# A change to a kernel

A Trainium2 kernel in raw Bass. Each change is traced through the code before it is run; then its result is given, and at the end why.

## The inputs

From the reference program:

~~~python
kernel_name = 'mk_conv_seq_d4_conv_nhwc512_r4_fe2bd6'
~~~

The reference program's inputs, by name, type and shape:

~~~text
x: float32 [8, 16, 16, 128]
L0_conv_Wq: float32 [128, 16]
L0_conv_bq: float32 [16]
L0_conv_Wk: float32 [128, 16]
L0_conv_bk: float32 [16]
L0_conv_Wv: float32 [128, 128]
L0_conv_bv: float32 [128]
L0_conv_gamma: float32 [1]
L1_conv_w1: float32 [2, 8, 16, 16]
L1_conv_b1: float32 [2, 8, 16]
L1_conv_w2: float32 [2, 8, 16, 16]
L1_conv_b2: float32 [2, 8, 16]
L2_conv_Wq: float32 [128, 16]
L2_conv_bq: float32 [16]
L2_conv_Wk: float32 [128, 16]
L2_conv_bk: float32 [16]
L2_conv_Wv: float32 [128, 128]
L2_conv_bv: float32 [128]
L2_conv_gamma: float32 [1]
L3_conv_gn_gamma: float32 [128]
L3_conv_gn_beta: float32 [128]
L3_conv_wq: float32 [128, 128]
L3_conv_bq: float32 [128]
L3_conv_wk: float32 [128, 128]
L3_conv_bk: float32 [128]
L3_conv_wv: float32 [128, 128]
L3_conv_bv: float32 [128]
L3_conv_wo: float32 [128, 128]
L3_conv_bo: float32 [128]
~~~

## The kernel

This version passes the check below. Parts that the changes do not touch are left out, as marked.

~~~python
from collections import namedtuple
from contextlib import ExitStack
import numpy as np
import concourse.bass as bass
from concourse import mybir
BATCH, HEIGHT, WIDTH, C = 8, 16, 16, 128
TOKENS = HEIGHT * WIDTH
TILE = 128
TILES = TOKENS // TILE
LAYERS = 4
MIXER, NORMED = 1, 3
CQ = C // 8
CV = C + 1
BLOCKS, BS = 8, 16
GROUPS = 32
SHRINK = 0.01
WARM_UP = 3
EPS = 1e-6
SCALE3 = 1.0 / float(np.sqrt(np.float32(C)))
FMAX = 3.0e38
ROWS = [[0, 8, 1, 2, 3, 13, 14, 15], [4, 5, 6, 7, 9, 10, 11, 12]]
XT_LOADS = [(0, 1), (1, 2), (2, 4), (4, BATCH)]
X_LOADS = [(0, 2), (2, BATCH)]
FIXED = 4
HALF = (TILE // 2 + FIXED // 2, TILE // 2)
SUMS = sum(HALF)
FREQ = 2 * SUMS
def frequency_orders():
    pairs, backward = [], []
    for rows in ROWS:
        fixed, first, second = [], [], []
        for h in rows:
            for v in range(WIDTH):
                partner = (-h % HEIGHT, -v % WIDTH)
                if partner == (h, v):
                    fixed.append((h, v))
                elif partner not in first:
                    first.append((h, v))
                    second.append(partner)
# ... lines 40 to 46 left out
    def cas(a, n):
        t = 2.0 * np.pi * ((a % n) / n)
        return np.cos(t) + np.sin(t)
# ... lines 50 to 55 left out
        def table(order):
            return np.array([[cas(w * v, WIDTH) if h == g else 0.0 for g, v in order]
                             for h, w in tokens])
# ... lines 59 to 63 left out
    return {
        "ident": eye, "cas": cas(np.outer(c, c), C), "forward": np.hstack(forward),
        "backward": np.hstack(backward), "mask": mask, "half_average": half_average,
    }
CONSTANTS = ["cas", "forward", "backward", "mask", "half_average"]
CONSTANT_WIDTHS = [C, FREQ, TILES * TILE, C, C]
Job = namedtuple("Job", "layer image")
JOBS = [Job(layer, image) for layer in range(LAYERS) for image in range(BATCH)]
JOBS.insert(NORMED * BATCH, None)
SLOTS = len(JOBS) + 1
LAST = JOBS[-1]
def job_at(slot, back):
    return JOBS[slot - back] if 0 <= slot - back < len(JOBS) else None
def attends(job):
    return job is not None and job.layer != MIXER
def mixes(job):
    return job is not None and job.layer == MIXER
def scales(job):
    return attends(job) and job.layer > MIXER
def is_plain(job):
    return attends(job) and job.layer != NORMED
def by_age(now, plain, normed):
    if is_plain(job_at(now, plain)):
        return job_at(now, plain)
    last = job_at(now, normed)
    return last if last is not None and last.layer == NORMED else None
def plain_pair(job):
    return is_plain(job) and job.image % PAIR == 0
def nth(job):
    before = job.layer - (job.layer > MIXER)
    return (0 if mixes(job) else before * BATCH) + job.image + 1
PREPARED = {5: ["mixer0", "mixer1"], 7: ["mixer2", "mixer3"], 19: ["weights3", "values3"],
            21: ["bias3"]}
PAIR = 2
def completed_pair(job):
    if job is None or job.layer != NORMED - 1 or job.image % PAIR != PAIR - 1:
        return None
    return job.image // PAIR
HC = C // 2
HC = C // 2
GROUP = 32
GROUPED = C // GROUP
COLUMNS = ["b1k", "b1n", "b2k", "b2n", "gn_gamma", "gn_beta", "bq3", "bv3",
           "gamma0", "gamma2", "bq0", "bk0", "bq2", "bk2"]
def prepared_until(slot):
    return sum(len(names) for now, names in PREPARED.items() if now <= slot)
def build(nc, x_rows_d, x_t_d, ident_columns_d, constants_d, plain_d, values0_d, values_d,
          blocks_d, layer3_d, out):
    fp32 = mybir.dt.float32
    ALU = mybir.AluOpType
    ACT = mybir.ActivationFunctionType
    ctx = ExitStack()
    with ctx:
        def sb(name, shape):
            return ctx.enter_context(nc.sbuf_tensor(name, shape, fp32))
        def sem(name):
            return ctx.enter_context(nc.semaphore(name))
        ident_columns = sb("ident_columns", [C, C + len(COLUMNS)])
        ident = ident_columns[:, 0:C]
        column = {n: ident_columns[:, C + k:C + k + 1] for k, n in enumerate(COLUMNS)}
        constants = sb("constants", [C, sum(CONSTANT_WIDTHS)])
        at, views = 0, {}
        for name, width in zip(CONSTANTS, CONSTANT_WIDTHS):
            views[name] = constants[:, at:at + width]
            at += width
        plain = sb("plain", [C, 2, 2, GROUP])
        values0 = sb("values0", [C, 2 * C])
        values = sb("values", [C, 3 * C])
        blocks = sb("blocks", [C, 2, 3, BS])
        layer3 = sb("layer3", [C, 4 * C + 1])
# ... lines 134 to 182 left out
        banks = ctx.enter_context(nc.psum_tensor("banks", [128, 8, 512], fp32))
        def half(job):
            return job.image % 2
        QUARTER_BANKS = [0, 1, 6, 7]
        def energy_bank(job):
            return banks[:, half(job), :]
        def energy_quarter(job, group):
            at = half(job) * TILE
            return banks[:, QUARTER_BANKS[group], at:at + TILE]
        def energy_pair(job, tile):
            at, column_at = QUARTER_BANKS[2 * tile], half(job) * TILE
            return banks[:, at:at + 2, column_at:column_at + TILE]
        u_bank, z_bank = banks[:, 2, 0:TOKENS], banks[:, 2, 0:FREQ]
        qk_bank = banks[:, 2, :].rearrange("p (w i t) -> p w i t", w=2, i=PAIR)
        value_bank, w_bank = banks[:, 3, 0:TILES * CV], banks[:, 3, 0:FREQ]
        plain_value_bank = banks[:, 3, :].rearrange("p (i t c) -> p i t c", i=PAIR, t=TILES)
        mixed_bank, probs_t_bank = banks[:, 4, 0:TOKENS], banks[:, 5, :]
        def prepared_strip(k):
            return banks[:, 2, k * TOKENS:k * TOKENS + C + 3]
        def mean_bank(pair):
            return banks[:, 3 if pair < 2 else 6, 0:PAIR]
        def variance_bank(pair):
            return banks[:, 2 if pair == 0 else 7, 0:PAIR]
        def g_bank(job):
            return banks[:, 7 if job.image == 0 else 4, 0:TOKENS]
        def y_bank(job):
            return banks[:, half(job), 0:TOKENS]
        def result_bank(job):
            return banks[:, 4 if job.image >= BATCH - PAIR else 6 + half(job), :]
        next_to_last_turned_bank, next_to_last_mixed_bank = banks[:, 6, :], banks[:, 3, 0:TOKENS]
        def last_turned_bank(tile):
            return banks[:, 5 if tile else 7, 0:TOKENS].rearrange("p (m t) -> p m t", m=TILES)
        def last_mixed_bank(tile):
            return banks[:, 0 if tile else 2, 0:TILE]
        ident_loaded = sem("ident_loaded")
        plain_loaded = sem("plain_loaded")
        values0_loaded = sem("values0_loaded")
        values_loaded = sem("values_loaded")
        blocks_loaded = sem("blocks_loaded")
        constants_loaded = sem("constants_loaded")
        layer3_loaded = sem("layer3_loaded")
        xt_loaded = [sem(f"xt_loaded{k}") for k in range(len(XT_LOADS))]
        x_loaded = [sem(f"x_loaded{k}") for k in range(len(X_LOADS))]
        stored = sem("stored")
        next_to_last_copied, next_to_last_mixed = sem("next_to_last_copied"), sem(
            "next_to_last_mixed")
        last_scaled, last_turned_psum = sem("last_scaled"), sem("last_turned_psum")
        last_turned_ready, last_mixed = sem("last_turned_ready"), sem("last_mixed")
        last_done = sem("last_done")
        warm_up_ready = sem("warm_up_ready")
        strip_psum, strip_taken = sem("strip_psum"), sem("strip_taken")
        weights_ready = {n: sem(f"weights_ready{n}") for n in (0, 2, 3)}
        weights_parts = {0: 2, 2: 2, 3: 5}
        rows3_ready = sem("rows3_ready")
        halves_made = sem("halves_made")
        diagonal_ready = sem("diagonal_ready")
        mixer_ready = sem("mixer_ready")
        pool_constants = sem("pool_constants")
        u_psum, u_ready = sem("u_psum"), sem("u_ready")
        v_psum, v_ready = sem("v_psum"), sem("v_ready")
        energy_psum, negated_ready = sem("energy_psum"), sem("negated_ready")
        probs_ready, inverse_ready = sem("probs_ready"), sem("inverse_ready")
        scaled_ready = sem("scaled_ready")
        probs_t_psum, probs_t_ready = sem("probs_t_psum"), sem("probs_t_ready")
        mixed_psum = sem("mixed_psum")
        layer_done = {n: sem(f"layer_done{n}") for n in range(LAYERS)}
        z_psum, z_ready = sem("z_psum"), sem("z_ready")
# ... lines 250 to 260 left out
        def channels_first(job):
            if job.layer == 0:
                return xt_in[:, job.image, :]
            if job.layer == NORMED:
                return normed[:, job.image % 4, :]
            return stream[:, job.image, :]
        def wait_channels_first(engine, job):
            if job.layer == 0:
                engine.wait_ge(xt_loaded[[e > job.image for _, e in XT_LOADS].index(True)], 16)
            elif job.layer == NORMED:
                engine.wait_ge(normed_ready, job.image + 1)
            else:
                engine.wait_ge(layer_done[MIXER], job.image + 1)
        def strided(t, start, step, length):
            at = t[:, start:start + 1]
            return bass.AP(at.tensor, at.offset, [list(at.ap[0]), [step, 2], [1, length]])
        def flat(t):
            return t.rearrange("p t k -> p (t k)")
        def halves(columns):
            return columns.rearrange("p (a b) -> p a b", a=2)
        block = ctx.enter_context(nc.Block())
        def load_xt(engine, k):
            begin, end = XT_LOADS[k]
            engine.dma_start(flat(xt_in[:, begin:end]),
                             x_t_d[:, begin * TOKENS:end * TOKENS]).then_inc(xt_loaded[k], 16)
        def load_x(engine, k):
            begin, end = X_LOADS[k]
            at = TILES * C
            engine.dma_start(rows[:, begin:end].rearrange("p b t c -> p (b t c)"),
                             x_rows_d[:, begin * at:end * at]).then_inc(x_loaded[k], 16)
        def store(engine, i, at, tokens):
            engine.dma_start(out[:, i, at:at + tokens],
                             stream[:, i, at:at + tokens]).then_inc(stored, 16)
        @block.sync
        def _(sp):
            sp.dma_start(plain[:, :, :, :], plain_d).then_inc(plain_loaded, 16)
            for k in range(len(XT_LOADS)):
                load_xt(sp, k)
            sp.dma_start(blocks[:, :, :, :], blocks_d).then_inc(blocks_loaded, 16)
            sp.dma_start(constants[:, :], constants_d).then_inc(constants_loaded, 16)
            for i in range(BATCH - 1):
                sp.wait_ge(layer_done[NORMED], i + 1)
                store(sp, i, 0, TOKENS)
            sp.wait_ge(last_done, 1)
            store(sp, BATCH - 1, 0, TILE)
            sp.wait_ge(stored, (BATCH + 1) * 16)
        @block.gpsimd
        def _(pool):
            def attention_rows():
                pool.wait_ge(ident_loaded, 16)
                for row, name in ((bq3_rows, "bq3"), (bv3_rows, "bv3")):
                    pool.tensor_copy(row[:, :], column[name].to_broadcast([C, C])).then_inc(
                        rows3_ready, 1)
            def mixer_matrices():
                pool.wait_ge(blocks_loaded, 16)
                pool.tensor_tensor(sum_dif[:, 0], blocks[:, 0, 1:3], blocks[:, 1, 1:3],
                                   ALU.add).then_inc(halves_made, 1)
                pool.tensor_tensor(sum_dif[:, 1], blocks[:, 0, 1:3], blocks[:, 1, 1:3],
                                   ALU.subtract).then_inc(halves_made, 1)
                pool.wait_ge(halves_made, 2)
                pool.tensor_scalar(half_sum[:, :, :, :], sum_dif[:, :, :, :], 0.5, None,
                                   ALU.mult).then_inc(halves_made, 1)
                pool.wait_ge(halves_made, 3)
                pool.wait_ge(constants_loaded, 16)
                mask = views["mask"].rearrange("p (k o) -> p k o", k=BLOCKS)
                for part in range(2):
                    for which in range(3):
# ... lines 328 to 335 left out
            def scale_probs(job):
                at = job.image % 4
                for tile in range(TILES):
                    pool.wait_ge(inverse_ready, (nth(job) - 1) * TILES + tile + 1)
                    pool.tensor_tensor(probs[:, half(job), tile, :], probs[:, half(job), tile, :],
                                       inverse[:, at, tile:tile + 1].to_broadcast([TILE, TOKENS]),
                                       ALU.mult).then_inc(scaled_ready, 1)
            def channel_spreads(pair):
# ... lines 344 to 346 left out
                pool.tensor_tensor(
                    deviation[:, this], stats[:, this, :, 1],
                    group_mean[:, this].unsqueeze(2).to_broadcast([C, PAIR, 2]),
                    ALU.subtract).then_inc(spread_steps, 1)
                pool.tensor_scalar(inner[:, this], stats[:, this, :, 2], 2.0 / TOKENS, None,
                                   ALU.mult).then_inc(spread_steps, 1)
                pool.wait_ge(spread_steps, steps + 1)
# ... lines 354 to 390 left out
            def normalize(job):
                i = job.image
                pool.wait_ge(scale_steps, (i // PAIR + 1) * 4)
                if i >= 4:
                    pool.wait_ge(energy_psum, nth(job) - 4)
                pool.tensor_scalar(normed[:, i % 4, :], stream[:, i, :], gn_scale[:, i:i + 1],
                                   gn_shift[:, i:i + 1], ALU.mult, ALU.add).then_inc(
                                       normed_ready, 1)
            def slot(now):
                this, ahead, weighed = job_at(now, 0), job_at(now, -1), by_age(now, 2, 1)
                scale_pair = completed_pair(job_at(now, 6))
                spread_pair = completed_pair(job_at(now, 5))
                if ahead is not None and ahead.layer == NORMED:
                    normalize(ahead)
                if spread_pair is not None:
                    channel_spreads(spread_pair)
                if scale_pair is not None:
                    norm_scales(scale_pair)
                if scales(weighed) and weighed != LAST:
                    scale_probs(weighed)
                if mixes(this):
                    activate_other(this)
            pool.memset(minus_half[:, :], -0.5).then_inc(pool_constants, 1)
            attention_rows()
            mixer_matrices()
            pool.wait_ge(pool_constants, 1)
            for now in range(SLOTS):
                slot(now)
        @block.tensor
        def _(pe):
            def small_products(b, wq_t, bk_wk_t, bq, bq_rows):
                bk, wk_t = bk_wk_t[:, 0:1], bk_wk_t[:, 1:C + 1]
                nc.tensor.matmul(b[:, 0:C + 1], wq_t, bk_wk_t, start=True, stop=True)
                nc.tensor.matmul(b[:, C + 1:C + 2], wk_t, bq, start=True, stop=True)
                return nc.tensor.matmul(b[:, C + 2:C + 3], bq_rows, bk, start=True, stop=True)
            def prepare(name, k):
                b = prepared_strip(k)
                wv_t, wo = layer3[:, 2 * C + 1:3 * C + 1], layer3[:, 3 * C + 1:4 * C + 1]
                cas = views["cas"]
                a2, a2_t, b2_t = diagonal[:, 0, 1], diagonal[:, 0, 2], diagonal[:, 1, 2]
                if name == "weights3":
                    pe.wait_ge(layer3_loaded, 16)
                    pe.wait_ge(ident_loaded, 16)
                    pe.wait_ge(rows3_ready, 2)
                    mm = small_products(b, layer3[:, 0:C], layer3[:, C:2 * C + 1], column["bq3"],
                                        bq3_rows[:, :])
                elif name == "values3":
                    mm = nc.tensor.matmul(b[:, 0:C], wv_t, wo, start=True, stop=True)
                elif name == "bias3":
                    mm = nc.tensor.matmul(b[:, 0:C], bv3_rows[:, :], wo, start=True, stop=True)
                elif name == "mixer0":
                    pe.wait_ge(diagonal_ready, 7)
                    mm = nc.tensor.matmul(b[:, 0:C], cas, diagonal[:, 0, 0], start=True, stop=True)
                elif name == "mixer1":
                    mm = nc.tensor.matmul(b[:, 0:C], cas, diagonal[:, 1, 0], start=True, stop=True)
                elif name == "mixer2":
                    mm = nc.tensor.matmul(b[:, 0:C], a2_t, i_plus_b[:, :], start=True, stop=True)
                else:
                    nc.tensor.matmul(b[:, 0:C], b2_t, i_plus_b[:, :], start=True, stop=False)
                    nc.tensor.matmul(b[:, 0:C], ident, a2, start=False, stop=True)
                    mm = nc.tensor.matmul(b[:, C:C + 1], i_plus_b[:, :], column["b2k"],
                                          start=True, stop=True)
                mm.then_inc(strip_psum, 1)
            def project_u(job):
                wait_channels_first(pe, job)
                pe.wait_ge(u_ready, nth(job) - 1)
                if job.image == 0:
                    pe.wait_ge(group_var_ready, 1)
                    pe.wait_ge(weights_ready[NORMED], 1)
                nc.tensor.matmul(u_bank, uw[:, 0:C], channels_first(job), start=True,
                                 stop=True).then_inc(u_psum, 1)
            def project_pair(job, now):
                if prepared_until(now):
                    pe.wait_ge(strip_taken, prepared_until(now))
                if job == Job(MIXER + 1, 0):
                    pe.wait_ge(z_ready, BATCH)
                elif job.image > 0:
                    pe.wait_ge(u_ready, nth(job) - 1)
                for i in range(PAIR):
                    wait_channels_first(pe, Job(job.layer, job.image + i))
                    source = channels_first(Job(job.layer, job.image + i))
                    for which in range(2):
                        for group in range(GROUPED):
                            tile = group % TILES if which else group // TILES
                            at = group * GROUP
                            mm = nc.tensor.matmul(
                                qk_bank[at:at + GROUP, which, i],
                                plain[:, job.layer // 2, which],
                                source[:, tile * TILE:(tile + 1) * TILE], start=True, stop=True)
                mm.then_inc(u_psum, PAIR)
            def project_v(job):
                if job.image == 0:
                    pe.wait_ge(group_mean_ready, 2)
                    pe.wait_ge(weights_ready[NORMED], 5)
                pe.wait_ge(v_ready, nth(job) - 1)
                for tile in range(TILES):
                    mm = nc.tensor.matmul(value_bank[:, tile * CV:(tile + 1) * CV],
                                          channels_first(job)[:, tile * TILE:(tile + 1) * TILE],
                                          vw[NORMED][:, :], start=True, stop=True)
                mm.then_inc(v_psum, 1)
            def values_of_pair(job):
                if job.image == 0:
                    pe.wait_ge(weights_ready[job.layer], 2)
                if job == Job(MIXER + 1, 0):
                    pe.wait_ge(first_ready, BATCH)
                elif job.image > 0:
                    pe.wait_ge(v_ready, nth(job) - 1)
                if job == Job(NORMED - 1, BATCH - PAIR):
                    pe.wait_ge(group_mean_ready, 1)
                for i in range(PAIR):
                    source = channels_first(Job(job.layer, job.image + i))
                    for tile in range(TILES):
                        mm = nc.tensor.matmul(plain_value_bank[:, i, tile],
                                              source[:, tile * TILE:(tile + 1) * TILE],
                                              vw[job.layer][:, 0:C], start=True, stop=True)
                mm.then_inc(v_psum, PAIR)
            def energies(job):
                pe.wait_ge(u_ready, nth(job))
                if job.image == 0:
                    pe.wait_ge(negated_ready, (nth(job) - 1) * TILES)
                for tile in range(TILES):
                    mm = nc.tensor.matmul(
                        energy_bank(job)[:, tile * TOKENS:(tile + 1) * TOKENS],
                        u[:, half(job), tile, :], channels_first(job), start=True, stop=True)
                mm.then_inc(energy_psum, 1)
# ... lines 516 to 545 left out
            def mix_values(job):
                pe.wait_ge(probs_t_ready, nth(job))
                pe.wait_ge(v_ready, nth(job))
                n, i = job
                if i > 0:
                    pe.wait_ge(layer_done[n], i)
                elif n == NORMED:
                    pe.wait_ge(layer_done[n - 1], BATCH)
                elif n == MIXER + 1:
                    pe.wait_ge(layer_done[MIXER], BATCH)
                values_of = v[:, i]
                if n == 0:
                    for tile in range(TILES):
                        for m in range(TILES):
                            mm = nc.tensor.matmul(
                                mixed_bank[:, tile * C:(tile + 1) * C],
                                probs_t[:, half(job), m, tile * TILE:(tile + 1) * TILE],
                                values_of[:, m, 0:C], start=(m == 0), stop=(m == TILES - 1))
                else:
                    for m in range(TILES):
                        mm = nc.tensor.matmul(mixed_bank, values_of[:, m, 0:C],
                                              probs_t[:, half(job), m, :],
                                              start=(m == 0), stop=(m == TILES - 1))
                mm.then_inc(mixed_psum, 1)
            def transpose_last(tile):
                if tile > 0:
                    pe.wait_ge(probs_t_ready, nth(LAST) - 2)
                pe.wait_ge(last_scaled, tile + 1)
                for m in range(TILES):
                    mm = nc.tensor.transpose(
                        last_turned_bank(tile)[:, m],
                        probs[:, half(LAST), tile, m * TILE:(m + 1) * TILE], ident)
                mm.then_inc(last_turned_psum, 1)
# ... lines 579 to 590 left out
            def mix_next_to_last():
                job = JOBS[-2]
                pe.wait_ge(next_to_last_copied, 1)
                pe.wait_ge(v_ready, nth(LAST))
                for m in range(TILES):
                    mm = nc.tensor.matmul(next_to_last_mixed_bank, v[:, job.image, m, 0:C],
                                          probs_t[:, half(job), m, :],
                                          start=(m == 0), stop=(m == TILES - 1))
                mm.then_inc(next_to_last_mixed, 1)
            def mix_last(tile):
                pe.wait_ge(last_turned_ready, tile + 1)
                pe.wait_ge(u_ready, nth(LAST))
                pe.wait_ge(v_ready, nth(LAST))
                for m in range(TILES):
                    mm = nc.tensor.matmul(
                        last_mixed_bank(tile), v[:, LAST.image, m, 0:C],
                        probs_t[:, half(LAST), m, tile * TILE:(tile + 1) * TILE],
                        start=(m == 0), stop=(m == TILES - 1))
                mm.then_inc(last_mixed, 1)
# ... lines 610 to 626 left out
            def first_product(job):
                i = job.image
                pe.wait_ge(z_ready, i + 1)
                if i == 0:
                    pe.wait_ge(mixer_ready, 2)
                    pe.wait_ge(v_ready, BATCH)
                else:
# ... lines 634 to 639 left out
            def second_product(job):
                i = job.image
                pe.wait_ge(act_ready, (i + 1) * 2)
                pe.wait_ge(other_act_ready, (i + 1) * 2)
                if i == 0:
                    pe.wait_ge(mixer_ready, 6)
                if i < 2:
                    pe.wait_ge(negated_ready, BATCH * TILES)
                else:
                    pe.wait_ge(y_ready, i - 1)
                skip = FIXED // 2
                for tile, (at, step) in enumerate(((0, SUMS + skip), (HALF[0], SUMS))):
                    for side in range(2):
                        o = y_bank(job)[side * HC:(side + 1) * HC, tile * TILE:(tile + 1) * TILE]
                        mm = nc.tensor.matmul(
                            halves(o), second[:, side],
                            strided(hidden[:, half(job), side], at, step, TILE // 2),
                            start=True, stop=True)
                mm.then_inc(y_psum, 1)
            def backward_channels(job):
                i = job.image
                pe.wait_ge(y_ready, i + 1)
                if i == 0:
                    pe.wait_ge(negated_ready, BATCH * TILES)
                elif i == 1:
                    pe.wait_ge(layer_done[0], BATCH)
                else:
                    pe.wait_ge(g_ready, i)
                if i == BATCH - 1:
                    pe.wait_ge(layer_done[MIXER], i)
                for tile in range(TILES):
                    mm = nc.tensor.matmul(g_bank(job)[:, tile * C:(tile + 1) * C],
                                          y[:, half(job), tile * TILE:(tile + 1) * TILE],
                                          views["cas"], start=True, stop=True)
                mm.then_inc(g_psum, 1)
# ... lines 675 to 687 left out
            def backward_tokens(job):
                i = job.image
                pe.wait_ge(g_ready, i + 1)
                for tile in range(TILES):
                    mm = nc.tensor.matmul(result_bank(job)[:, tile * TILE:(tile + 1) * TILE],
                                          g[:, half(job), tile, :],
                                          views["backward"][:, tile * TILE:(tile + 1) * TILE],
                                          start=True, stop=True)
                mm.then_inc(back_psum, 1)
            def group_means(pair):
                pe.wait_ge(mean_sum_ready, pair + 1)
                if pair < 2:
                    pe.wait_ge(v_ready, (BATCH + BATCH - PAIR) + pair * PAIR)
                elif pair > 2:
                    pe.wait_ge(group_mean_ready, pair)
                nc.tensor.matmul(mean_bank(pair), views["half_average"],
                                 mean_sum[:, pair * PAIR:(pair + 1) * PAIR],
                                 start=True, stop=True).then_inc(group_mean_psum, 1)
            def group_variances(pair):
                pe.wait_ge(spread_ready, pair + 1)
                if pair == 0:
                    pe.wait_ge(u_ready, 2 * BATCH)
                else:
                    pe.wait_ge(negated_ready, 2 * BATCH * TILES)
                    pe.wait_ge(group_var_ready, pair)
                nc.tensor.matmul(variance_bank(pair), views["half_average"],
                                 spread[:, pair * PAIR:(pair + 1) * PAIR],
                                 start=True, stop=True).then_inc(variance_psum, 1)
            def slot(now):
                this, back1, back2, back3 = (job_at(now, k) for k in range(4))
                mean_pair, variance_pair = (completed_pair(job_at(now, k)) for k in (5, 6))
                if plain_pair(back2):
                    energies_of_pair(back2)
                if mixes(this):
                    forward_tokens(this)
                if attends(back1) and not is_plain(back1) and back1 != LAST:
                    energies(back1)
                if plain_pair(this):
                    project_pair(this, now)
                if attends(this) and not is_plain(this):
                    project_u(this)
                if plain_pair(back1):
                    values_of_pair(back1)
                if mean_pair is not None:
                    group_means(mean_pair)
                if variance_pair is not None:
                    group_variances(variance_pair)
                if now in PREPARED:
                    pe.wait_ge(u_ready, nth(this))
                    for k, name in enumerate(PREPARED[now]):
                        prepare(name, k)
                if mixes(back2) and by_age(now, 4, 3):
                    second_product(back2)
                if by_age(now, 4, 3):
                    mix_values(by_age(now, 4, 3))
                if mixes(back3):
                    backward_channels(back3)
                if mixes(back2) and not by_age(now, 4, 3):
                    second_product(back2)
                if mixes(this):
                    first_product(this)
                if attends(this) and not is_plain(this):
                    project_v(this)
                if this == LAST:
                    energies(this)
                if mixes(back3):
                    turn(back3)
                    backward_tokens(back3)
                if by_age(now, 3, 2):
                    transpose_probs(by_age(now, 3, 2))
            pe.wait_ge(warm_up_ready, 1)
            for _ in range(WARM_UP):
                nc.tensor.matmul(banks[:, 0, 0:TOKENS], warm_up[:, 0:C], warm_up[:, :],
                                 start=True, stop=True)
            pe.wait_ge(plain_loaded, 16)
            for now in range(len(JOBS)):
                slot(now)
            transpose_next_to_last()
            mix_values(JOBS[-3])
            mix_next_to_last()
            for tile in range(TILES):
                transpose_last(tile)
            for tile in range(TILES):
                mix_last(tile)
        @block.scalar
        def _(act):
            def move_u(job):
                act.wait_ge(u_psum, nth(job))
                nc.scalar.activation(flat(u[:, half(job)]), u_bank, ACT.Identity,
                                     bias=uw[:, C:C + 1]).then_inc(u_ready, 1)
            def move_pair(job):
                act.wait_ge(u_psum, nth(job) + PAIR - 1)
                for which, name in enumerate(("bq", "bk")):
                    move = nc.scalar.activation(
                        qk[:, job.image // PAIR % 2, which], qk_bank[:, which], ACT.Identity,
                        bias=column[f"{name}{job.layer}"])
                move.then_inc(u_ready, PAIR)
            def exponents(job):
                for tile in range(TILES):
                    act.wait_ge(negated_ready, (nth(job) - 1) * TILES + tile + 1)
                    if tile == 0 and nth(job) > 2:
                        act.wait_ge(inverse_ready, (nth(job) - 2) * TILES)
                    nc.scalar.activation(probs[:, half(job), tile, :], negated[:, half(job), tile, :],
                                         ACT.Exp, bias=lowest[:, half(job), tile:tile + 1],
                                         scale=-1.0,
                                         accum_out=total[:, half(job), tile:tile + 1]).then_inc(
                                             probs_ready, 1)
            def move_probs(job):
                act.wait_ge(probs_t_psum, nth(job))
                nc.scalar.activation(flat(probs_t[:, half(job)]), probs_t_bank,
                                     ACT.Copy).then_inc(probs_t_ready, 1)
            def move_z(job):
                act.wait_ge(z_psum, job.image + 1)
                nc.scalar.activation(z[:, half(job)], z_bank, ACT.Copy).then_inc(z_ready, 1)
            def move_of_sums(job):
                act.wait_ge(w_psum, job.image + 1)
                nc.scalar.activation(of_sums[:, half(job)], w_bank[:, 0:SUMS],
                                     ACT.Copy).then_inc(of_sums_ready, 1)
            def shrink_top(job):
                act.wait_ge(y_psum, job.image + 1)
                nc.scalar.activation(y_top[:, half(job)], y_bank(job), ACT.Relu,
                                     bias=y_bias[:, 0:1]).then_inc(y_top_ready, 1)
            def move_g(job):
                act.wait_ge(g_psum, job.image + 1)
                nc.scalar.activation(flat(g[:, half(job)]), g_bank(job),
                                     ACT.Copy).then_inc(g_ready, 1)
            def move_turned(job):
                act.wait_ge(back_psum, job.image + 1)
                nc.scalar.activation(turned[:, half(job)], result_bank(job)[:, TOKENS:2 * TOKENS],
                                     ACT.Copy).then_inc(turned_ready, 1)
            def slot(now):
                this, back1, back2, back3 = (job_at(now, k) for k in range(4))
                if by_age(now, 4, 3):
                    move_probs(by_age(now, 4, 3))
                if mixes(this):
                    move_z(this)
                if mixes(back3):
                    move_g(back3)
                if attends(this) and not is_plain(this):
                    move_u(this)
                if by_age(now, 2, 1):
                    exponents(by_age(now, 2, 1))
                if plain_pair(this):
                    move_pair(this)
                if mixes(back2):
                    shrink_top(back2)
                if mixes(this):
                    move_of_sums(this)
                if mixes(back3):
                    move_turned(back3)
            act.dma_start(ident_columns[:, :], ident_columns_d).then_inc(ident_loaded, 16)
            act.wait_ge(warm_up_ready, 1)
            nc.scalar.activation(act_warm[:, :], warm_up[:, 0:1], ACT.Exp)
            act.dma_start(values0[:, :], values0_d).then_inc(values0_loaded, 16)
            act.wait_ge(ident_loaded, 16)
            for now in range(SLOTS):
                slot(now)
                if now == 0:
                    load_x(act, 0)
                    act.dma_start(values[:, :], values_d).then_inc(values_loaded, 16)
                    load_x(act, 1)
                if now == 3:
                    act.dma_start(layer3[:, :], layer3_d).then_inc(layer3_loaded, 16)
            for tile in range(TILES):
                act.wait_ge(last_turned_psum, tile + 1)
                nc.scalar.activation(probs_t[:, half(LAST), :, tile * TILE:(tile + 1) * TILE],
                                     last_turned_bank(tile), ACT.Copy).then_inc(
                                         last_turned_ready, 1)
            act.wait_ge(last_done, 2)
            store(act, BATCH - 1, TILE, TILE)
        @block.vector
        def _(dve):
            def attention_weights(b):
                nc.vector.tensor_scalar(uw[:, :], b[:, 1:C + 2], -SCALE3, None,
                                        ALU.mult).then_inc(weights_ready[3], 1)
                nc.vector.tensor_scalar(vw[3][:, C:CV], b[:, 0:1], SCALE3, None,
                                        ALU.mult).then_inc(weights_ready[3], 1)
                nc.vector.tensor_scalar(vb[3][:, C:CV], b[:, C + 2:C + 3], SCALE3, None,
                                        ALU.mult).then_inc(weights_ready[3], 1)
            def gated_values(n):
                loaded = values0 if n == 0 else values
                gamma = column["gamma0" if n == 0 else "gamma2"]
                dve.wait_ge(values0_loaded if n == 0 else values_loaded, 16)
                nc.vector.tensor_scalar(vw[n][:, 0:C], loaded[:, 0:C], gamma, None,
                                        ALU.mult).then_inc(weights_ready[n], 1)
                nc.vector.tensor_scalar(vb[n][:, 0:C], loaded[:, C:2 * C], gamma,
                                        None, ALU.mult).then_inc(weights_ready[n], 1)
            def take_prepared(name, k, made):
                dve.wait_ge(strip_psum, made)
                b = prepared_strip(k)
                if name == "weights3":
                    attention_weights(b)
                elif name == "values3":
                    nc.vector.tensor_copy(vw[3][:, 0:C], b[:, 0:C]).then_inc(weights_ready[3], 1)
                elif name == "bias3":
                    dve.wait_ge(values_loaded, 16)
                    nc.vector.tensor_tensor(vb[3][:, 0:C], b[:, 0:C], values[:, 2 * C:3 * C],
                                            ALU.add).then_inc(weights_ready[3], 1)
                else:
                    k = int(name[-1])
                    if k < 2:
                        nc.vector.tensor_copy(mixer[:, k], b[:, 0:C]).then_inc(mixer_ready, 1)
                    else:
                        at = (k - 2) * HC
                        nc.vector.tensor_copy(second[at:at + HC, 0], b[0:HC, 0:HC])
                        nc.vector.tensor_copy(second[at:at + HC, 1], b[HC:C, HC:C]).then_inc(
                            mixer_ready, 1)
                if name == "mixer3":
                    for k, sign in ((0, -1.0), (1, 1.0)):
                        nc.vector.tensor_scalar(y_bias[:, k:k + 1], b[:, C:C + 1], column["b2n"],
                                                sign * SHRINK, ALU.add, ALU.add).then_inc(
                                                    mixer_ready, 1)
                made = {"weights3": (weights_ready[3], 3), "values3": (weights_ready[3], 4),
                        "bias3": (weights_ready[3], 5), "mixer3": (mixer_ready, 6)}
                ready, count = made.get(name, (mixer_ready, int(name[-1]) + 1))
                dve.wait_ge(ready, count)
                nc.vector.sem_inc(strip_taken, 1)
            def move_v(job):
                if job.image == 0:
                    dve.wait_ge(weights_ready[NORMED], 5)
                dve.wait_ge(v_psum, nth(job))
                nc.vector.tensor_tensor(
                    v[:, job.image], value_bank.rearrange("p (t k) -> p t k", t=TILES),
                    vb[NORMED][:, :].unsqueeze(1).to_broadcast([TILE, TILES, CV]),
                    ALU.add).then_inc(v_ready, 1)
            def move_pair_of_v(job):
                i = job.image
                if i == 0:
                    dve.wait_ge(weights_ready[job.layer], 2)
                dve.wait_ge(v_psum, nth(job) + PAIR - 1)
                nc.vector.tensor_tensor(
                    v[:, i:i + PAIR, :, 0:C].rearrange("p i t c -> p (i t) c"),
                    plain_value_bank.rearrange("p i t c -> p (i t) c"),
                    vb[job.layer][:, 0:C].unsqueeze(1).to_broadcast([TILE, PAIR * TILES, C]),
                    ALU.add).then_inc(v_ready, PAIR)
            def negate_energies(job):
                if job.layer == NORMED:
                    dve.wait_ge(v_ready, nth(job))
                dve.wait_ge(energy_psum, nth(job) + (PAIR - 1 if plain_pair(job) else 0))
                for tile in range(TILES):
                    if is_plain(job):
                        nc.vector.tensor_scalar(
                            negated[:, half(job), tile, :].rearrange("p (t k) -> p t k", t=TILES),
                            energy_pair(job, tile), -1.0, FMAX, ALU.mult, ALU.min,
                            accum_out=lowest[:, half(job), tile:tile + 1]).then_inc(
# ... lines 933 to 939 left out
            def invert_total(job, tile):
                dve.wait_ge(probs_ready, (nth(job) - 1) * TILES + tile + 1)
                nc.vector.reciprocal(inverse[:, job.image % 4, tile:tile + 1],
                                     total[:, half(job), tile:tile + 1]).then_inc(
                                         inverse_ready, 1)
            def add_residual(job):
# ... lines 946 to 956 left out
                else:
                    if n == NORMED:
                        dve.wait_ge(normed_ready, i + 1)
                    add = nc.vector.tensor_tensor(stream[:, i, :], mixed_bank,
                                                  stream[:, i, :], ALU.add)
                add.then_inc(layer_done[n], 1)
            def copy_next_to_last():
                dve.wait_ge(probs_t_psum, nth(LAST) - 1)
                nc.vector.tensor_copy(flat(probs_t[:, half(JOBS[-2])]),
                                      next_to_last_turned_bank).then_inc(next_to_last_copied, 1)
            def add_next_to_last_residual():
                dve.wait_ge(next_to_last_mixed, 1)
                own = stream[:, JOBS[-2].image, :]
                nc.vector.tensor_tensor(own, next_to_last_mixed_bank, own, ALU.add).then_inc(
                    layer_done[NORMED], 1)
            def scale_last(tile):
                dve.wait_ge(inverse_ready, (nth(LAST) - 1) * TILES + tile + 1)
                nc.vector.tensor_scalar(
                    probs[:, half(LAST), tile, :], probs[:, half(LAST), tile, :],
                    inverse[:, LAST.image % 4, tile:tile + 1], None, ALU.mult).then_inc(
                        last_scaled, 1)
            def add_last_residual(tile):
                dve.wait_ge(last_mixed, tile + 1)
                own = stream[:, LAST.image, tile * TILE:(tile + 1) * TILE]
                nc.vector.tensor_tensor(own, last_mixed_bank(tile), own, ALU.add).then_inc(
                    last_done, 1)
            def channel_stats(job):
                i = job.image
                dve.wait_ge(layer_done[NORMED - 1], i + 1)
                nc.vector.bn_stats(stats[:, i].rearrange("p e s -> p (e s)"),
                                   stream[:, i, :]).then_inc(stats_ready, 1)
            def sum_means(pair):
                this = slice(pair * PAIR, (pair + 1) * PAIR)
                dve.wait_ge(stats_ready, (pair + 1) * PAIR)
                nc.vector.tensor_tensor(mean_sum[:, this], stats[:, this, 0, 1],
                                        stats[:, this, 1, 1], ALU.add).then_inc(mean_sum_ready, 1)
            def move_means(pair):
                dve.wait_ge(group_mean_psum, pair + 1)
                nc.vector.tensor_copy(group_mean[:, pair * PAIR:(pair + 1) * PAIR],
                                      mean_bank(pair)).then_inc(group_mean_ready, 1)
            def shifted_variance(pair):
                dve.wait_ge(variance_psum, pair + 1)
                nc.vector.tensor_scalar(group_var[:, pair * PAIR:(pair + 1) * PAIR],
                                        variance_bank(pair), EPS, None,
                                        ALU.add).then_inc(group_var_ready, 1)
            def shrink(job):
                i = job.image
                dve.wait_ge(y_top_ready, i + 1)
                if i == 0:
                    dve.wait_ge(mixer_ready, 6)
                nc.vector.scalar_tensor_tensor(
                    y[:, half(job)], y_bank(job), y_bias[:, 1:2], y_top[:, half(job)], ALU.add,
                    ALU.min).then_inc(y_ready, 1)
            def partners_results(job):
                i = job.image
                dve.wait_ge(of_sums_ready, i + 1)
                if i >= 2:
                    dve.wait_ge(other_act_ready, (i - 1) * 2)
                of_differences = w_bank[:, SUMS:FREQ]
                nc.vector.tensor_tensor(first[:, half(job), 0:SUMS], of_sums[:, half(job)],
                                        of_differences, ALU.add)
                nc.vector.tensor_tensor(first[:, half(job), SUMS:FREQ], of_sums[:, half(job)],
                                        of_differences, ALU.subtract).then_inc(first_ready, 1)
# ... lines 1020 to 1029 left out
            def add_turned(job):
                i = job.image
                dve.wait_ge(back_psum, i + 1)
                dve.wait_ge(turned_ready, i + 1)
                nc.vector.tensor_tensor(stream[:, i, :], result_bank(job)[:, 0:TOKENS],
                                        turned[:, half(job)],
                                        ALU.add).then_inc(layer_done[MIXER], 1)
            def slot(now):
                this, back1, back2, back3 = (job_at(now, k) for k in range(4))
                moved_pair, shifted_pair = (completed_pair(job_at(now, k)) for k in (5, 6))
                weighed, mixed = by_age(now, 2, 1), by_age(now, 4, 3)
                if plain_pair(back2) or scales(weighed) and not is_plain(weighed):
                    negate_energies(weighed)
                if plain_pair(back1):
                    move_pair_of_v(back1)
                if moved_pair is not None:
                    move_means(moved_pair)
                if shifted_pair is not None:
                    shifted_variance(shifted_pair)
                for k, name in enumerate(PREPARED.get(now, [])):
                    take_prepared(name, k, prepared_until(now))
                if weighed is not None:
                    invert_total(weighed, 0)
                if plain_pair(weighed):
                    invert_total(weighed, 1)
                if mixed is not None:
                    add_residual(mixed)
                if mixes(back2):
                    shrink(back2)
                if attends(this) and not is_plain(this):
                    move_v(this)
                if weighed is not None and not plain_pair(weighed):
                    invert_total(weighed, 1)
                if mixes(this):
                    partners_results(this)
                    activate(this)
                if mixed is not None and mixed.layer == NORMED - 1:
                    channel_stats(mixed)
                if completed_pair(mixed) is not None:
                    sum_means(completed_pair(mixed))
                if mixes(back3):
                    add_turned(back3)
                if plain_pair(back2):
                    negate_energies(back1)
                if this == LAST:
                    negate_energies(this)
                if now == 6:
                    gated_values(2)
# ... lines 1078 to 1090 left out
def kernel(**inputs):
# ... lines 1092 to 1095 left out
    def side_by_side(parts):
        return np.ascontiguousarray(np.concatenate(parts, axis=1))
    def grouped(bias):
        return np.tile(np.pad(bias, (0, GROUP - CQ)), GROUPED)
    def rows(bias):
        return np.broadcast_to(bias[None, :], (C, C))
    def stacked(w):
        return w.transpose(1, 2, 0, 3).reshape(C, 2, BS)
    w1, w2 = a["L1_conv_w1"], a["L1_conv_w2"]
    b1, b2 = a["L1_conv_b1"].reshape(2, C), a["L1_conv_b2"].reshape(2, C)
    cols = [b1[0], b1[1], b2[0], b2[1], a["L3_conv_gn_gamma"], a["L3_conv_gn_beta"],
# ... lines 1107 to 1109 left out
            grouped(a["L2_conv_bk"])]
    plain = np.stack([np.stack([a[f"L{n}_conv_{w}"] for w in ("Wq", "Wk")], axis=1)
                      for n in (0, 2)], axis=1)
    x = a["x"][:, np.array(ROWS)].reshape(BATCH, TILES, TILE, C)
    arrays = {
# ... lines 1115 to 1117 left out
        "constants": side_by_side([tables[n] for n in CONSTANTS]),
        "plain": np.ascontiguousarray(np.pad(plain, ((0, 0), (0, 0), (0, 0), (0, GROUP - CQ)))),
        "values0": side_by_side([a["L0_conv_Wv"], rows(a["L0_conv_bv"])]),
        "values": side_by_side([a["L2_conv_Wv"], rows(a["L2_conv_bv"]),
                                rows(a["L3_conv_bo"])]),
        "blocks": np.ascontiguousarray(np.stack(
            [stacked(w1), stacked(w2), stacked(w2.transpose(0, 1, 3, 2))], axis=2)),
        "layer3": side_by_side([a["L3_conv_wq"].T, a["L3_conv_bk"][:, None], a["L3_conv_wk"].T,
                                a["L3_conv_wv"].T, a["L3_conv_wo"]]),
    }
    nc = bacc.Bacc("TRN2", target_bir_lowering=False, num_devices=1)
    args = [nc.dram_tensor(f"in_{n}", t.shape, mybir.dt.float32, kind="ExternalInput").ap()
            for n, t in arrays.items()]
    out = nc.dram_tensor("out", (C, BATCH, TOKENS), mybir.dt.float32,
# ... lines 1132 to 1137 left out
~~~

## The check

Each version is built for the chip and then run in the instruction-level simulator with its race detector on. The run must end, and the outputs must be finite and agree with the reference within bounds. A version can fail by a data race, a semaphore race, a deadlock, NaN or inf, wrong values, a read of memory that it has not written, or a refusal by the build. The simulator fills memory that was never written with NaN and refuses most reads of bytes that still belong to an earlier tile. The race detector takes semaphore waits and drains, with what follows from them, as order. Queue order serves between TensorE's matmuls and transposes, except in the row-tile case below; on another engine it does not order a compute instruction's write after an earlier compute instruction's read, whatever the distance. It also counts as data races, when nothing orders them, two engines on one PSUM bank and 32-partition quadrant, reads included; two matmuls from different row tiles of one tiling mode into one bank and quadrant; and two Pool instructions in which different Q7 cores both read or both write the same 16 partitions, the cores being counted from each operand's start partition. A wait on an engine's compute instruction covers its earlier compute instructions. Most reads of SBUF or PSUM bytes last written under another tensor's name are refused, padding included.

## Change 1, to the kernel above

~~~diff
--- before.py
+++ after.py
@@ -92,8 +92,8 @@
 def nth(job):
     before = job.layer - (job.layer > MIXER)
     return (0 if mixes(job) else before * BATCH) + job.image + 1
-PREPARED = {5: ["mixer0", "mixer1"], 7: ["mixer2", "mixer3"], 19: ["weights3", "values3"],
-            21: ["bias3"]}
+PREPARED = {5: ["mixer0", "mixer1"], 7: ["mixer2", "mixer3"], 19: ["bias3"],
+            21: ["weights3", "values3"]}
 PAIR = 2
 def completed_pair(job):
     if job is None or job.layer != NORMED - 1 or job.image % PAIR != PAIR - 1:
@@ -215,7 +215,7 @@
         def last_mixed_bank(tile):
             return banks[:, 0 if tile else 2, 0:TILE]
         ident_loaded = sem("ident_loaded")
-        plain_loaded = sem("plain_loaded")
+        plain_loaded, plain2_loaded = sem("plain_loaded"), sem("plain2_loaded")
         values0_loaded = sem("values0_loaded")
         values_loaded = sem("values_loaded")
         blocks_loaded = sem("blocks_loaded")
@@ -293,7 +293,6 @@
                              stream[:, i, at:at + tokens]).then_inc(stored, 16)
         @block.sync
         def _(sp):
-            sp.dma_start(plain[:, :, :, :], plain_d).then_inc(plain_loaded, 16)
             for k in range(len(XT_LOADS)):
                 load_xt(sp, k)
             sp.dma_start(blocks[:, :, :, :], blocks_d).then_inc(blocks_loaded, 16)
@@ -437,6 +436,8 @@
                 elif name == "values3":
                     mm = nc.tensor.matmul(b[:, 0:C], wv_t, wo, start=True, stop=True)
                 elif name == "bias3":
+                    pe.wait_ge(layer3_loaded, 16)
+                    pe.wait_ge(rows3_ready, 2)
                     mm = nc.tensor.matmul(b[:, 0:C], bv3_rows[:, :], wo, start=True, stop=True)
                 elif name == "mixer0":
                     pe.wait_ge(diagonal_ready, 7)
@@ -456,13 +457,14 @@
                 pe.wait_ge(u_ready, nth(job) - 1)
                 if job.image == 0:
                     pe.wait_ge(group_var_ready, 1)
-                    pe.wait_ge(weights_ready[NORMED], 1)
+                    pe.wait_ge(weights_ready[NORMED], 2)
                 nc.tensor.matmul(u_bank, uw[:, 0:C], channels_first(job), start=True,
                                  stop=True).then_inc(u_psum, 1)
             def project_pair(job, now):
                 if prepared_until(now):
                     pe.wait_ge(strip_taken, prepared_until(now))
                 if job == Job(MIXER + 1, 0):
+                    pe.wait_ge(plain2_loaded, 16)
                     pe.wait_ge(z_ready, BATCH)
                 elif job.image > 0:
                     pe.wait_ge(u_ready, nth(job) - 1)
@@ -730,7 +732,7 @@
                     values_of_pair(back1)
                 if mean_pair is not None:
                     group_means(mean_pair)
-                if variance_pair is not None:
+                if variance_pair == 0:
                     group_variances(variance_pair)
                 if now in PREPARED:
                     pe.wait_ge(u_ready, nth(this))
@@ -740,6 +742,8 @@
                     second_product(back2)
                 if by_age(now, 4, 3):
                     mix_values(by_age(now, 4, 3))
+                if variance_pair is not None and variance_pair > 0:
+                    group_variances(variance_pair)
                 if mixes(back3):
                     backward_channels(back3)
                 if mixes(back2) and not by_age(now, 4, 3):
@@ -835,6 +839,7 @@
                     move_of_sums(this)
                 if mixes(back3):
                     move_turned(back3)
+            act.dma_start(plain[:, 0], plain_d[:, 0]).then_inc(plain_loaded, 16)
             act.dma_start(ident_columns[:, :], ident_columns_d).then_inc(ident_loaded, 16)
             act.wait_ge(warm_up_ready, 1)
             nc.scalar.activation(act_warm[:, :], warm_up[:, 0:1], ACT.Exp)
@@ -844,6 +849,7 @@
                 slot(now)
                 if now == 0:
                     load_x(act, 0)
+                    act.dma_start(plain[:, 1], plain_d[:, 1]).then_inc(plain2_loaded, 16)
                     act.dma_start(values[:, :], values_d).then_inc(values_loaded, 16)
                     load_x(act, 1)
                 if now == 3:
@@ -897,8 +903,8 @@
                         nc.vector.tensor_scalar(y_bias[:, k:k + 1], b[:, C:C + 1], column["b2n"],
                                                 sign * SHRINK, ALU.add, ALU.add).then_inc(
                                                     mixer_ready, 1)
-                made = {"weights3": (weights_ready[3], 3), "values3": (weights_ready[3], 4),
-                        "bias3": (weights_ready[3], 5), "mixer3": (mixer_ready, 6)}
+                made = {"weights3": (weights_ready[3], 4), "values3": (weights_ready[3], 5),
+                        "bias3": (weights_ready[3], 1), "mixer3": (mixer_ready, 6)}
                 ready, count = made.get(name, (mixer_ready, int(name[-1]) + 1))
                 dve.wait_ge(ready, count)
                 nc.vector.sem_inc(strip_taken, 1)
~~~

### Trace

**Step 1. Hunks in order.**
- `PREPARED`: slot 19 now makes `bias3`; slot 21 makes `weights3` and `values3`. Touches the bank 2 strips, `strip_psum`, `strip_taken`, `uw`, `vw[3]`, `vb[3]`.
- New semaphore `plain2_loaded`.
- SP loses its load of all of `plain`.
- `bias3` in `prepare` gains waits on `layer3_loaded` 16 and `rows3_ready` 2.
- `project_u`, image 0: `weights_ready[NORMED]` threshold goes from 1 to 2.
- `project_pair`, `Job(2, 0)`: new wait on `plain2_loaded`.
- `group_variances` for pairs above 0 moves behind `mix_values` on PE (bank 7).
- ACT loads `plain[:, 0]` first of all, and `plain[:, 1]` after slot 0.
- `made`: counts become 4, 5 and 1.

**Step 2. Slot table.** `JOBS.insert(24, None)`: layer 0 is slots 0–7, the mixer 8–15, layer 2 16–23, None 24, layer 3 25–32. `prepared_until` is 2 from slot 5, 4 from 7, 5 from 19 and 7 from 21 (formerly 6 from 19).

**Step 3. Strips in bank 2.** Does a strip collide with the `qk_bank` pair or with another strip? Slot 19 is layer 2 image 3, `nth` = 8+3+1 = 12. `pe.wait_ge(u_ready, 12)` is met once `move_pair` for images 2 and 3 has read bank 2. `bias3` writes columns 0:128 and raises `strip_psum` to 5; DVE waits for 5, reads, waits for its own increment, then raises `strip_taken` to 5. At slot 20 `project_pair` waits for `strip_taken` 5 before rewriting bank 2. Slot 21 waits for `u_ready` 14, writes columns 0:131 and 256:384, and only the last increment reaches 7. DVE waits for 7 before reading either strip, so PE does not write the bank during the reads. Slot 22 waits for `strip_taken` 7. Ordered throughout.

**Step 4. Operands of the reordered preparations.** `bias3` reads `bv3_rows` and `wo` from `layer3`. These are now first read here, and the added waits `pe.wait_ge(layer3_loaded, 16)` and `pe.wait_ge(rows3_ready, 2)` cover both. The `layer3` DMA is issued after ACT's slot 3, and Pool makes the rows before its slot loop. On DVE `dve.wait_ge(values_loaded, 16)` still stands before `values[:, 2C:3C]` is read. `weights3` keeps its own three waits, and `values3` follows it on PE.

**Step 5. Counts of `weights_ready[3]`.** Order on DVE: `bias3` 1; then `uw` 2, `vw` column 3, `vb` column 4; then `vw[3][:, 0:C]` 5. `made` asks for 1, 4 and 5, which matches. Could `project_u`'s wait for 2 pass without `uw`? The first increment belongs to `bias3`, which DVE itself awaits before slot 21. The second is `uw`'s, and later ones come from the same strict-FIFO engine and cover the earlier ones. So 2 implies `uw`. `move_u` reads the bias column of `uw`, written by that same instruction, and stands behind `u_psum`. `project_v` and `move_v` wait for 5, the total, so `vw[3]` and `vb[3]` are complete.

**Step 6. Splitting the `plain` load.** Which dimension is the layer? The host stacks Wq and Wk on axis 1, then layers `(0, 2)` on axis 1 again, so shape is [C, layer, which, 32]. The matmul reads `plain[:, job.layer // 2, which]`: 0 for layer 0, 1 for layer 2. `plain[:, 0]` and `plain_d[:, 0]` both have [128, 2, 32], 64 floats contiguous per partition, and both sides agree. The two DMAs write disjoint bytes and have separate semaphores, so a shared count cannot be met by the wrong transfer.

PE waits for `plain_loaded` 16 before the slots. For layer 2 the wait on `plain2_loaded` comes at `Job(2, 0)`, slot 16, before any matmul on `plain[:, 1]`; images 2, 4 and 6 follow on the same PE stream. The `z_ready` wait in that branch remains. Issuing from ACT is legal for a plain copy. The Trainium skill's DMA page says a full count of 16 means all data landed on HWDGE, and both waits are for 16. The printed code has no other reader of `plain`.

**Step 7. ACT start.** Does the new first DMA stall ACT? It waits on nothing. `ident_loaded` still precedes the slots. `plain[:, 1]` is issued after slot 0, long before slot 16, and ACT's slot 0 does not need it. No cycle.

**Step 8. Variances moved behind `mix_values`.** Completed pairs at distance 6: pair 0 slot 23 (unmoved), pair 1 slot 25, pair 2 slot 27, pair 3 slot 29. DVE runs `shifted_variance` before `add_residual` in the same slot, so could `mix_values` now need something DVE gives only afterwards?
- Slot 25: `mix_values` of layer 2 image 5 waits for `layer_done[2]` 5, which DVE gives at slot 24 with image 4. `probs_t_ready` comes from ACT's first action in slot 25, after PE's transpose of slot 24, whose scaling Pool did in slot 23. Nothing there needs `group_var_ready` 2.
- Slot 27: image 7 needs `layer_done[2]` 7, given at DVE slot 26. Its scaling is in Pool slot 25, behind `norm_scales(1)`, which needs variance 1 of slot 25. That is earlier, so no cycle.
- Slot 29: `by_age(29, 4, 3)` is layer 3 image 1, needing `layer_done[3]` 1 from DVE slot 28. Its probabilities are scaled in Pool slot 27, behind `norm_scales(2)`, supplied in slot 27. No cycle.

DVE's `negate_energies` at slots 27 and 29 precedes `shifted_variance`; its energies come early in the PE slot. Parts of `norm_scales`, `channel_spreads` and `transpose_probs` are unseen.

**Step 9. Waits that moved with it.** `group_variances(1)` carries `negated_ready` 32. Who relied on that? In slot 25 only `mix_values` now precedes it, writing bank 4 under `layer_done`. `group_means(2)` writes bank 6 with only `mean_sum_ready` of its own, but it runs at slot 26, after the wait of slot 25. Still covered. Bank 7 for pair 1 follows `negated_ready` 32, met at DVE slot 24; pairs 2 and 3 follow `group_var_ready` 2 and 3, so DVE has read the earlier result. Later `normalize` calls need `scale_steps` 8 from Pool slot 25 (images 2, 3), 12 from slot 27 and 16 from slot 29, each in a later slot than its supplier. Image 6 is normalised at slot 30, behind slot 29.

**Step 10. Pair 0.** `variance_pair == 0` leaves it in place at slot 23, bank 2, behind `u_ready` 16; `None == 0` is false. `project_u` at slot 25 still waits for `group_var_ready` 1 before bank 2 is overwritten.

**Step 11. Weighing.** No fault was found. The riskiest new access is `uw` in `project_u`, after the increments were renumbered; `pe.wait_ge(weights_ready[NORMED], 2)` closes it. Next is the moved variance, closed by `layer_done` counts from the preceding slot. The remaining doubt lies in left-out lines. The forecast is that the version passes.

Verdict before the run: it passes the check (chance of passing: 93 in 100).

### Result

The version passed the check. It also gave the right result on a Trainium2 chip.

## Why change 1 passed

A near version failed with a data race:

~~~text
RaceCondition: Single-core race (core 0)
READ(layer3) without proper synchronization with prior op WRITE(layer3) that updates layer3_loaded to 16, but this READ only waited on layer3_loaded >= 0. The prior op is SDMA packets on HWDGE queue of Activation (qActDynamicHW) engines 0,1,2,3,4,5,6,7,8,9,10,11,12,13,14,15 (#7 on engine 0).
Prior Instruction I-1218 : ACT DMACopy out=[dt.float32@layer3_set:[[513, 128], [1, 513]]] in=[dt.float32@in_layer3_set:[[513, 128], [1, 513]]] queue=qActDynamicHW mode=Copy oob_is_err=True cce_op=AluOpType.bypass single_packet=False ant_dge_precooked=True  update:S[layer3_loaded]+=16
[cut]
~~~

From that version to this one:

~~~diff
--- before.py
+++ after.py
@@ -437,4 +437,6 @@
                     mm = nc.tensor.matmul(b[:, 0:C], wv_t, wo, start=True, stop=True)
                 elif name == "bias3":
+                    pe.wait_ge(layer3_loaded, 16)
+                    pe.wait_ge(rows3_ready, 2)
                     mm = nc.tensor.matmul(b[:, 0:C], bv3_rows[:, :], wo, start=True, stop=True)
                 elif name == "mixer0":
~~~

The change reverses the order in which PE first touches the `layer3` tile. Before it, slot 19 ran `weights3`, whose `pe.wait_ge(layer3_loaded, 16)` and `pe.wait_ge(rows3_ready, 2)` stood ahead of every later use on PE, so `bias3` at slot 21 needed no waits of its own. Now `bias3` runs at slot 19. Its matmul reads `wo`, a slice of `layer3`, two slots before `weights3` waits.

The added pair of waits under `elif name == "bias3":` restores the order. The near version differs only in lacking them. Its message says a read of `layer3` "only waited on layer3_loaded >= 0" after the ACT load. The reader is cut off, but in the near version this matmul is the only printed read of `layer3` with no wait on `layer3_loaded` ahead of it on PE. Issuing the load after ACT's slot 3 is no substitute: the message demands the semaphore, and the Trainium skill's DMA page says that only the full 16 means that all data landed.

The message does not show whether `rows3_ready` was also indispensable.

The renumbering holds too: `bias3` makes `weights_ready[3]` 1, `uw` makes it 2, and `project_u` now waits for 2. The passing result covers the split `plain` load and the moved variances as well.

The trace in hindsight. Step 4 decided it: it saw that `bv3_rows` and `wo` are "now first read here" and closed both on the added waits, the lines whose absence failed the near version. Step 11 ranked `uw` as the riskiest access instead; the passing run bears out the threshold of 2, and no run printed here shows what the old threshold of 1 would do. Step 8's slot tables recount correctly, but its claims about what `norm_scales` and the scaling need rest partly on left-out lines, as it says; step 9's `scale_steps` totals rest on them too. The pass settles the doubt over a deadlock from the later `group_variances` and over the bank 6 and 7 order, both in the simulator and, for the values, on the chip. The near version on a chip: not run.

To carry over. When preparations that share a DMA-loaded tile are reordered on one engine, find which is now the first reader and check that the load's full-count wait, or a wait from which the load's completion follows, stands before it, not before the former first reader.
